# A change to a kernel

A Trainium2 kernel in raw Bass. Each change is traced through the code before it is run; then its result is given, and at the end why.

## The inputs

From the reference program:

~~~python
kernel_name = 'mk_gnn_resnorm_d4_gnn_r8_8b0f88'
~~~

The reference program's inputs, by name, type and shape:

~~~text
x: float32 [12500, 32]
src: int32 [212500]
dst: int32 [212500]
edge_attr_3: float32 [212500, 3]
L0_gnn_W1: float32 [32, 64]
L0_gnn_b1: float32 [64]
L0_gnn_W2: float32 [64, 64]
L0_gnn_b2: float32 [64]
L0_gnn_W3: float32 [64, 64]
L0_gnn_b3: float32 [64]
L0_gnn_W4: float32 [64, 32]
L0_gnn_b4: float32 [32]
L2_gnn_W1: float32 [64, 32, 32]
L2_gnn_R1: float32 [32, 32]
L2_gnn_b1: float32 [32]
L2_gnn_g1: float32 [32]
L2_gnn_be1: float32 [32]
L2_gnn_W2: float32 [64, 32, 32]
L2_gnn_R2: float32 [32, 32]
L2_gnn_b2: float32 [32]
L2_gnn_g2: float32 [32]
L2_gnn_be2: float32 [32]
L2_gnn_W3: float32 [64, 32, 32]
L2_gnn_R3: float32 [32, 32]
L2_gnn_b3: float32 [32]
L2_gnn_g3: float32 [32]
L2_gnn_be3: float32 [32]
L3_gnn_w: float32 [4, 32, 32]
L3_gnn_fc_w: float32 [1, 64]
L3_gnn_fc_b: float32 [1]
L3_gnn_bias: float32 [32]
~~~

## The kernel

This version passes the check below. Parts that the changes do not touch are left out, as marked.

~~~python
from contextlib import ExitStack
import concourse.bass as bass
from concourse import mybir
F32 = mybir.dt.float32
BF16 = mybir.dt.bfloat16
F16 = mybir.dt.float16
I32 = mybir.dt.int32
ALU = mybir.AluOpType
ACT = mybir.ActivationFunctionType
AX = mybir.AxisListType
P = 128
N = 12500
C = 32
HID = 64
NT = -(-N // P)
NP = NT * P
LAST_ROWS = N - (NT - 1) * P
E = 212500
G = 16
TW = 12
GW = 144
# ... lines 22 to 27 stand in the diff
HALVES = RING * TURNS
WIN = P
BT = 7
BN = BT * P
QT = P // C
# ... lines 33 to 35 left out
LINEAR = ["gin1", "gin2", "gcn1", "gcn2"]
LW = 12
DT = 832
DENSE = {"gin1": 416, "gin2": 640, "gcn1": DT, "gcn2": DT}
UNIT = {"gin1": 32, "gin2": 40, "gcn1": 32, "gcn2": 32}
NEAR_TURNS = {"gin1": 13, "gin2": 8, "gcn1": 13, "gcn2": 13}
UPT = 2
PIECES = {"gin1": 2, "gin2": 2, "gcn1": 3, "gcn2": 3}
STEPS = 8
SPLIT1 = 3 * C + 1
OCT = 8
HIS = 11
NCH = 9
CODES = NCH * HIS * LW
GROUP = NCH * HIS * LW * OCT
KS = 4
K12 = KS * KS
BASIS = KS + K12
STARTS = (0, 352, 704, 1056, 1408)
SIZES = (384, 384, 384, 384, 256)
MOST = max(SIZES)
SEAM = 8
HEADS = 4
SCAL = 2 * HEADS
L3ROW = C + SCAL
BIG = 1.0e30
TABLE_PARTS = ((0, 25), (25, 50), (50, 75), (75, NT))
PARTS = len(TABLE_PARTS)
# ... lines 64 to 67 left out
def chunk_halves(q):
    return STARTS[q] // G, SIZES[q] // G, sum(SIZES[:q]) // G
def near_halves(p):
    return (ET - DENSE.get(p, 0)) // G
class Signal:
    WAY = ["close"]
    def __init__(self, sem, plan, lead=0, wide=None):
        self.sem, self.lead = sem, lead
        self.plans = {"close": plan, "wide": plan if wide is None else wide}
        self.bases = {}
        for way, events in self.plans.items():
            n, self.bases[way] = 0, {}
            for phase in events:
                self.bases[way][phase] = n
                n += events[phase]
    @property
    def plan(self):
        return self.plans[self.WAY[0]]
    def events(self, phase):
        return self.plan[phase]
    def done(self, phase, k):
        return k + (self.bases[self.WAY[0]][phase] + self.lead + 1)
def build(nc, x, src_tile, dst_tile, dst_base, half_base, src_row, dst_ext, attr_tile, gW1, gb1, gW2, gb2, gW3, gb3,
          gW4, gb4, sW, sR, sb_, sg, sbe, aw, fc_w, fc_b, abias, out):
    ctx = ExitStack()
    with ctx:
        def sb(name, shape, dt=F32):
            return ctx.enter_context(nc.sbuf_tensor(name, shape, dt))
        def sem(name):
            return ctx.enter_context(nc.semaphore(name))
        tab_h = nc.dram_tensor("tab_h", [NP, HID], F32).ap()
        tabs = {n: nc.dram_tensor(f"tab_{n}", [NP, C], F32).ap() for n in ("gcn1", "gcn2", "sp1", "sp2", "sp3")}
        tab_att = nc.dram_tensor("tab_att", [NP, L3ROW], F32).ap()
        basis_d = nc.dram_tensor("basis_d", [P, ET * BASIS], F32).ap()
# ... lines 102 to 104 left out
        TABLE = {"gin1": x, "gin2": tab_h, "gcn1": tabs["gcn1"], "gcn2": tabs["gcn2"], "sp1": tabs["sp1"],
                 "sp2": tabs["sp2"], "sp3": tabs["sp3"], "collect": tab_att}
        ROW = {p: C for p in TABLE}
        ROW["gin2"], ROW["collect"] = HID, L3ROW
        PASSES = ["gin1", "gin2", "gcn1", "gcn2", "sp1", "sp2", "sp3", "collect", "apply"]
        SPLINE = ["sp1", "sp2", "sp3"]
# ... lines 111 to 113 left out
        nodes = sb("nodes", [P, SCAL * ET])
        yn = nodes[:, 0:NT * C].rearrange("p (t c) -> p t c", c=C)
        rn = nodes[:, NT * C:2 * NT * C].rearrange("p (t c) -> p t c", c=C)
        tb_at = SCAL * ET - NT * HID
        tb_h = nodes[:, tb_at:tb_at + NT * HID].rearrange("p (t c) -> p t c", c=HID)
# ... lines 119 to 124 stand in the diff
        loc = sb("loc", [P, ET + G])
        firsts_of = sb("firsts_of", [33, ET], I32)
        base = firsts_of[0:1, :]
        offs = firsts_of[32:33, :]
        code = xc_flat[:, 0:DT]
# ... lines 130 to 142 left out
        def piece(p, r):
            n = UNIT[p] // OCT * (GROUP // NCH)
            if p == "gin1":
                return pieces1[:, r * n // 2:(r + 1) * n // 2].bitcast(BF16).rearrange("p (g n) -> p g n", n=GROUP // NCH)
            return nodes[:, r * n // 2:(r + 1) * n // 2].bitcast(BF16).rearrange("p (g n) -> p g n", n=GROUP // NCH)
        tile_of = [nodes[:, b * SCAL * MOST:(b + 1) * SCAL * MOST].rearrange("p (c t) -> p c t", c=SCAL) for b in range(2)]
        seg_at = 2 * SCAL * MOST
        row_of = nodes[:, seg_at:seg_at + SCAL * MOST]
# ... lines 151 to 157 stand in the diff
        work = sb("work", [P, 11144])
        at = [0]
        def carve(words):
            at[0] += words
            assert at[0] <= 11144
            return work[:, at[0] - words:at[0]]
        carve(RING * G * C)
        bs = carve(2 * G * BASIS).rearrange("p (h t k) -> p h t k", h=2, k=BASIS)
# ... lines 166 to 171 left out
        at[0] = fork
        mom = carve(2 * K12 * (GW + TW)).rearrange("p (h k n) -> p h k n", h=2, k=K12)
        vb = carve(AHEAD * K12 * TW).rearrange("p (s k j) -> p s k j", s=AHEAD, k=K12)
        at[0] = fork
        oh_half = carve(2 * G * GW).rearrange("p (h t j) -> p h t j", h=2, j=GW)
        uh = carve(SUBS * SUB * P).rearrange("p (s t n) -> p s t n", s=SUBS, n=P)
        at[0] = RING * G * L3ROW
# ... lines 179 to 182 left out
        at[0] = RING * G * HID
        oh_rows = carve(2 * G * WIN).rearrange("p (h t j) -> p h t j", h=2, j=WIN)
        at[0] = RING * G * HID
        oh_near2 = carve(2 * G * LW).rearrange("p (h t j) -> p h t j", h=2, j=LW)
        near_fork = at[0]
        high_mid = carve(NT * HID).bitcast(BF16).rearrange("p (t c) -> p t c", c=2 * HID)
        at[0] = near_fork + 11 * P
        parts3g = carve(NT * 3 * C // 2).bitcast(BF16).rearrange("p (t c) -> p t c", c=3 * C)
        at[0] = 3 * G * (C + 4)
        oh_near1 = carve(2 * G * LW).rearrange("p (h t j) -> p h t j", h=2, j=LW)
        parts1 = carve(NT * (SPLIT1 + 1) // 2).bitcast(BF16).rearrange("p (t c) -> p t c", c=SPLIT1 + 1)
# ... lines 194 to 199 stand in the diff
        at[0] -= NT * C
        stats6 = carve(6 * C).rearrange("p (c s) -> p c s", s=6)
        spread = carve(5 * C).rearrange("p (s c) -> p s c", c=C)
        at[0] = 0
        cst = [carve(ET) for _ in range(2)]
# ... lines 205 to 216 left out
        attr = sb("attr", [P, 2, G, 3])
        hat = sb("hat", [P, G, 3, KS])
        bas = sb("bas", [P, 2, G, BASIS])
# ... lines 220 to 223 left out
        iota_f = sb("iota_f", [P, GW])
# ... lines 225 to 256 left out
        idx = sb("idx", [P, RING, G], I32)
# ... lines 258 to 263 left out
        ps = ctx.enter_context(nc.psum_tensor("ps", [P, 8, 512], F32))
# ... lines 265 to 267 left out
        near_basis = ps[:, 7, 0:2 * G * KS].rearrange("p (h t k) -> p h t k", h=2, k=KS)
        halves, subs = HALVES, HALVES * SUBS
        AGGREGATES = [p for p in PASSES if p != "collect"]
# ... lines 271 to 274 left out
        onehot_ready = Signal(sem("onehot_ready"), {**{p: near_halves(p) + 1 for p in LINEAR}, "apply": chunked},
                              wide={p: halves + (p in LINEAR) for p in AGGREGATES})
        sums_ready = Signal(sem("sums_ready"), {**near_subs, "apply": chunked * SUBS}, lead=RING * SUBS, wide=every)
        added = Signal(sem("added"), {p: SUB * near_subs[p] for p in LINEAR}, lead=2 * SUB,
                       wide={p: ET for p in AGGREGATES})
        u_ready = Signal(sem("u_ready"), {**made_u, "apply": chunked * SUBS}, lead=RING * SUBS, wide=made_u)
        ut_ps = Signal(sem("ut_ps"), {}, lead=2, wide={p: subs for p in SPLINE})
        ut_ready = Signal(sem("ut_ready"), {}, lead=2, wide={p: subs for p in SPLINE})
        z_ready = Signal(sem("z_ready"), {}, lead=4, wide={p: 2 * subs for p in SPLINE})
        y_ready = Signal(sem("y_ready"), {}, lead=4 * SUBS, wide={p: 2 * subs for p in SPLINE})
        msg_ready = Signal(sem("msg_ready"), {}, wide={p: 2 * subs for p in SPLINE})
        v_ready = Signal(sem("v_ready"), {p: ET for p in SPLINE}, lead=2 * G, wide={})
        mom_ps = Signal(sem("mom_ps"), {p: ET for p in SPLINE}, lead=8, wide={})
        mom_added = Signal(sem("mom_added"), {p: ET for p in SPLINE}, lead=8, wide={})
        mom_zero = Signal(sem("mom_zero"), {p: halves + 2 for p in SPLINE}, wide={})
        agg_ps = Signal(sem("agg_ps"), {p: halves + 1 for p in SPLINE}, lead=2, wide={})
        agg_added = Signal(sem("agg_added"), {**{p: halves + 1 for p in SPLINE}, "apply": chunked}, lead=2, wide={})
        lo_made = Signal(sem("lo_made"), {"gin1": DT // SUB}, wide={})
        code_made = Signal(sem("code_made"), {"gin1": DT}, wide={})
        built = Signal(sem("built"), {"gin1": DT}, lead=4, wide={})
        evicted = Signal(sem("evicted"), {"gin1": DT}, lead=2, wide={})
        units = {p: DENSE[p] // UNIT[p] for p in UNIT}
        adds = {p: UNIT[p] for p in UNIT}
        piece_used = Signal(sem("piece_used"), {p: units[p] * NCH for p in UNIT}, lead=3, wide={})
        unit_added = Signal(sem("unit_added"), {p: units[p] * adds[p] for p in UNIT}, lead=2 * max(adds.values()), wide={})
        src_in = sem("src_in")
        parts_ready = sem("parts_ready")
        acc_clear = sem("acc_clear")
        counts_out = [sem("counts_out0"), sem("counts_out1")]
        piece_in = [sem(f"piece_in{r}") for r in range(3)]
# ... lines 305 to 311 stand in the diff
        exp_asked, exp_done, alpha_made = sem("exp_asked"), sem("exp_done"), sem("alpha_made")
        scal_copied = Signal(sem("scal_copied"), {"collect": halves}, lead=RING)
        idx_in = [sem(f"idx_in{r}") for r in range(RING)]
        basis_in = [sem("basis_in0"), sem("basis_in1")]
        gathered = {p: [sem(f"got_{p}{r}") for r in range(RING)] for p in TABLE if p not in SPLINE}
        quarter_in = [[sem(f"quarter_in{r}{s}") for s in range(SUBS)] for r in range(RING)]
# ... lines 318 to 324 stand in the diff
        consts = sem("consts")
        loads = sem("loads")
        rw_clear = sem("rw_clear")
        xload = sem("xload")
# ... lines 329 to 335 left out
        stored = sem("stored")
# ... lines 337 to 340 left out
        hid_ready = Signal(sem("hid_ready"), {p: BLOCKS for p in HIDDEN}, lead=2)
        fm_ps = Signal(sem("fm_ps"), {"gin1": BLOCKS})
        out_ps = Signal(sem("out_ps"), {p: BLOCKS for p in NODE}, lead=2)
        out_done = Signal(sem("out_done"), {p: BLOCKS for p in NODE}, lead=4)
        fm_done = Signal(sem("fm_done"), {"gin1": BLOCKS}, lead=1)
# ... lines 346 to 348 left out
        turned_ps = Signal(sem("turned_ps"), {p: BLOCKS for p in TURNED}, lead=2)
        turned = Signal(sem("turned"), {p: BLOCKS for p in TURNED}, lead=2)
        proj_ps = Signal(sem("proj_ps"), {p: BLOCKS for p in PROJ}, lead=2)
        proj_done = Signal(sem("proj_done"), {p: BLOCKS for p in PROJ}, lead=2)
# ... lines 353 to 380 left out
        def ring_uses(p, close, r):
            n = 0
            for q in PASSES[:PASSES.index(p)]:
                ring = ring_of(q, close)
                n += (near_halves(q) if close else halves) // ring if r < ring else 0
            return n
# ... lines 387 to 401 left out
        def gin1_loads(o, b, first):
            place = {(max(o, 1), 3): [2 * o + 1], (o, 6): [2 * o + 2]}
            if first:
                place = {(4, 3): [0, 1], (5, 3): [2], (5, 6): [3], (6, 0): [4], (6, 3): [5], (6, 6): [6], (7, 0): [7],
# ... lines 406 to 414 left out
        def near_plan(p):
            hpt = near_halves(p) // NEAR_TURNS[p]
# ... lines 417 to 421 left out
        def hold(eng, name, s, value):
            eng.wait_ge(s, value)
            if name == "pool":
                eng.sem_inc(asked_pool, 1)
# ... lines 426 to 433 left out
        def rows(p, r):
            w = {"gin1": C + 4, "apply": L3ROW}.get(p) or ROW[p]
            return work[:, r * G * w:(r + 1) * G * w].rearrange("p (t c) -> p t c", c=w)
# ... lines 437 to 442 left out
        STORES = ["gin2", "gcn1", "gcn2", "sp1", "sp2", "sp3", "collect"]
# ... lines 444 to 464 left out
        def _(sp):
# ... lines 466 to 476 left out
            def index_loads(p, close=True):
                near, ring = close and p in UNIT, ring_of(p, close)
                turns, hpt = (NEAR_TURNS[p], near_halves(p) // NEAR_TURNS[p]) if near else (TURNS, RING)
                first = DENSE[p] if near else 0
                if near and p == "gin1":
                    def load_idx(i, j):
                        r, use = j % ring, (hpt // ring) * i + j // ring
                        if not (isinstance(use, int) and use == 0):
                            sp.wait_ge(gathered[p][r], use * (16 * G))
                        sp.dma_start(idx[:, r, :],
                                     src_tile[:, bass.ds((hpt * i + j) * G + first, G)]).then_inc(idx_in[r], 16)
# ... lines 488 to 495 left out
                with sp.Fori(0, turns) as i:
                    for j in range(hpt):
                        k, r, h = hpt * i + j, j % ring, j % 2
                        tile0 = k * G + first
                        use = (hpt // ring) * i + j // ring
                        if p != "apply":
                            half_landed(sp, "sp", p, r, use)
                            sp.dma_start(idx[:, r, :], src_tile[:, bass.ds(tile0, G)]).then_inc(idx_in[r], 16)
                        if p == "gin1":
                            sp.wait_ge(bas_ready.sem, bas_ready.done(p, k - 2))
# ... lines 506 to 515 stand in the diff
                            sp.wait_ge(u_ready.sem, u_ready.done(p, SUBS * (k - 2) + SUBS - 1))
                            sp.dma_start(rows(p, h).rearrange("p t c -> p (t c)"),
                                         edge_rows[:, bass.ds(tile0 * L3ROW, G * L3ROW)]).then_inc(rows_in[h], 16)
            sp.dma_start(src_i, src_tile[:, 0:DT]).then_inc(src_in, 16)
            def load_segments(q):
                n, e0 = SIZES[q], P * STARTS[q]
                flat_src = src_row.rearrange("p e -> (p e)")
                if q:
                    sp.wait_ge(alpha_made, q)
                for dst, src in ((dst_row, dst_ext[1 + e0:1 + e0 + P * n]), (before_row, dst_ext[e0:e0 + P * n]),
                                 (after_row, dst_ext[2 + e0:2 + e0 + P * n]), (self_row, flat_src[e0:e0 + P * n])):
                    sp.dma_start(dst[:, 0:n].bitcast(I32), src.rearrange("(p e) -> p e", p=P)).then_inc(seg_in, 16)
            def load_rows(q, j):
                first, n, before = chunk_halves(q)
                k, m = first + j, before + j
                sp.wait_ge(u_ready.sem, u_ready.done("apply", SUBS * (m - 2) + SUBS - 1))
                sp.wait_ge(rows_out[k % RING], 16 * (k // RING + 1))
                sp.dma_start(weigh_in[:, m % 2, :, :].rearrange("p t c -> p (t c)"),
                             edge_rows[:, k * (G * L3ROW):(k + 1) * (G * L3ROW)]).then_inc(rows_in[m % 2], 16)
            def collect_in_chunks():
                sp.dma_start(xc_flat[:, 0:ET].bitcast(I32), dst_tile).then_inc(near_in, 16)
# ... lines 537 to 565 stand in the diff
                sp.dma_start(cnt_d.unsqueeze(0), acc[C:C + 1, 0:NP]).then_inc(cnt_out, 16)
                sp.wait_ge(cnt_out, 16)
# ... lines 568 to 576 stand in the diff
                    if p == "collect":
                        for dst, src in ((t1, dst_ext[1:1 + P * ET]), (pen_f, dst_ext[0:P * ET]),
# ... lines 579 to 585 stand in the diff
                        sp.wait_ge(rows_out[r], 16 * TURNS)
                    sp.wait_ge(table_ready, PARTS * (len(STORES) + 1))
                    index_loads("apply", close)
                sp.wait_ge(table_ready, PARTS * (len(STORES) + (1 if close else 2)))
                full = NT - 1
# ... lines 591 to 596 left out
        def _(pool):
# ... lines 598 to 608 left out
            def gathers(p, close=True):
                near, ring = close and p in UNIT, ring_of(p, close)
                turns, hpt = (NEAR_TURNS[p], near_halves(p) // NEAR_TURNS[p]) if near else (TURNS, RING)
                if near and p != "gin1":
                    before = LINEAR[LINEAR.index(p) - 1]
                    for b in range(BLOCKS):
                        cols = slice(b * BN, (b + 1) * BN if b < BLOCKS - 1 else NP + WIN)
                        hold(pool, "pool", out_ps.sem, out_ps.done(before, b))
                        if p == "gin2":
                            pool.memset(acc[HID:P, cols], 0.0).then_inc(acc_clear, 1)
                        else:
                            pool.memset(acc[C:2 * C, cols], 0.0)
                            pool.memset(acc[2 * C:3 * C, cols], 0.0).then_inc(acc_clear, 1)
                if p != "gin1":
# ... lines 623 to 644 stand in the diff
            two_ways(pool, rest)
        @block.tensor
        def _(pe):
            lead_in(pe, "pe")
            asked = [0]
# ... lines 650 to 653 left out
            def window_sums(p, k, h, s, rhs_row):
# ... lines 655 to 660 left out
                last.then_inc(sums_ready.sem, 1)
            def turns_of_rows(p, k, s):
                g = SUBS * k + s
                hold(pe, "pe", u_ready.sem, u_ready.done(p, g))
# ... lines 665 to 707 left out
                pe.wait_ge(added.sem, added.done(p, SUB * (g - (1 if p == "gin1" else 2)) + SUB - 1))
# ... lines 709 to 717 left out
                pe.wait_ge(evicted.sem, evicted.done("gin1", n - 2))
# ... lines 719 to 736 left out
            def near_gin1(p):
                hpt = near_halves(p) // NEAR_TURNS[p]
# ... lines 739 to 743 left out
                def turn_(i, first=False):
                    for o in range(STEPS):
                        for x, (j, s) in enumerate(gin1_subs(o)):
                            k, h, r = hpt * i + j, j % 2, j % 3
                            if s == 0:
                                hold(pe, "pe", onehot_ready.sem, onehot_ready.done(p, k))
                                hold(pe, "pe", gathered[p][r], ((hpt // 3) * i + (j // 3 + 1)) * (16 * G))
                            near_sums(p, k, h, s, lambda q: rows(p, r)[:, s * SUB + q, 0:acc_rows(p)])
                            for b in range(3 * x, min(3 * x + 3, OCT)):
                                build_counts(OCT * (STEPS * i + o) + b, b)
                            c = gin1_chunk(o, x, first)
                            if c is not None:
                                dense(i, c)
# ... lines 757 to 943 left out
                    pe.wait_ge(evicted.sem, evicted.done("gin1", DT - 1))
# ... lines 945 to 973 left out
        def _(act):
# ... lines 975 to 1014 left out
            def store_basis():
                with act.Fori(0, HALVES // 2) as i:
                    for h in range(2):
                        k = 2 * i + h
                        act.wait_ge(bas_ready.sem, bas_ready.done("gin1", k))
                        act.dma_start(basis_d[:, bass.ds(k * (G * BASIS), G * BASIS)],
                                      bas[:, h, :, :].rearrange("p t k -> p (t k)")).then_inc(bas_out[h], 16)
            def store_counts():
                def load_piece(unit, c):
                    before = NCH * unit + (c - (2 if c >= 2 else 2 * c + 1))
                    hold(act, "act", piece_used.sem, piece_used.done("gin1", before))
                    if c == 0:
                        for h in range(2):
# ... lines 1028 to 1036 stand in the diff
                        out_ = staged_counts[:, h, :].rearrange("p (q m t w) -> p q m t w", q=3, t=OCT, w=LW)
                        for b in range(OCT):
                            hold(act, "act", built.sem, built.done("gin1", OCT * k + b))
                            if b == 0:
                                hold(act, "act", counts_out[h], 16 * (STEPS // 2) * i + 16 * (o // 2 + 1))
# ... lines 1042 to 1053 stand in the diff
                        act.dma_start(counts_d[bass.ds(k, 1), :, :, :].rearrange("g c p n -> p (g c) n"),
                                      staged_counts[:, h, :].rearrange("p (c n) -> p c n", c=NCH)).then_inc(counts_out[h], 16)
# ... lines 1056 to 1063 stand in the diff
                    turn_(2 * i + 2)
                turn_(NEAR_TURNS["gin1"] - 2)
                turn_(NEAR_TURNS["gin1"] - 1, last=True)
            def load_counts(p):
                groups, npr = UNIT[p] // OCT, PIECES[p]
                with act.Fori(0, NEAR_TURNS[p]) as i:
                    for c in range(UPT * NCH):
                        u, ch = divmod(c, NCH)
                        hold(act, "act", piece_used.sem, piece_used.done(p, UPT * NCH * i + (c - npr)))
# ... lines 1073 to 1094 left out
            def collect():
# ... lines 1096 to 1104 left out
            def collect_in_chunks():
                def keep(k):
# ... lines 1107 to 1110 left out
                    for q in range(len(STARTS)):
                        first, n, _ = chunk_halves(q)
# ... lines 1113 to 1126 left out
                late = {}
# ... lines 1128 to 1192 left out
        def _(dve):
# ... lines 1194 to 1197 left out
            def link(ins):
                count[0] += 1
                ins.then_inc(chain, 1)
                dve.wait_ge(chain, count[0])
            class TurnLink:
                def __init__(self, i, n):
                    self.i, self.n, self.k = i, n, 0
                def __call__(self, ins):
                    self.k += 1
                    assert self.k <= self.n
                    ins.then_inc(turn_chain, 1)
                    dve.wait_ge(turn_chain, self.i * self.n + (turn_base[0] + self.k))
                def close(self, turns):
                    assert self.k == self.n
                    turn_base[0] += self.n * turns
# ... lines 1213 to 1324 left out
            def make_basis(tl, i, h):
                hold(dve, "dve", attr_in[h], (i + 1) * 16)
                hold(dve, "dve", bas_out[h], i * 16)
                a = attr[:, h, :, :]
                link_ = tl
                link_(v.tensor_scalar(a, a, float(KS - 1), float(KS - 1), ALU.mult, ALU.min))
                flat_hat = hat[:, :, :, :].rearrange("p t d k -> p (t d) k")
                link_(v.scalar_tensor_tensor(flat_hat, a.rearrange("p t d -> p (t d)").unsqueeze(2).broadcast_to([P, 3 * G, KS]),
                                             0.0, iota_f[:, 0:KS].unsqueeze(1).broadcast_to([P, 3 * G, KS]),
                                             ALU.max, ALU.subtract))
                link_(v.scalar_tensor_tensor(flat_hat, flat_hat, -1.0, flat_hat, ALU.mult, ALU.min))
                link_(v.tensor_scalar(flat_hat, flat_hat, 1.0, 0.0, ALU.add, ALU.max))
                v.tensor_copy(bas[:, h, :, 0:KS], hat[:, :, 0, :])
                v.tensor_tensor(bas[:, h, :, KS:].rearrange("p t (a b) -> p t a b", b=KS),
                                hat[:, :, 2, :].unsqueeze(3).broadcast_to([P, G, KS, KS]),
                                hat[:, :, 1, :].unsqueeze(2).broadcast_to([P, G, KS, KS]), ALU.mult).then_inc(bas_ready.sem, 1)
# ... lines 1341 to 1345 left out
            def one_hots_ahead(p, k, h, s):
                hold(dve, "dve", sums_ready.sem, sums_ready.done(p, SUBS * (k - 2) + s))
                tiles = slice(s * SUB, (s + 1) * SUB)
                ins = v.tensor_tensor(oh_rows[:, h, tiles, :], iota_f[:, 0:WIN].unsqueeze(1).broadcast_to([P, SUB, WIN]),
# ... lines 1350 to 1377 left out
            def messages(p, k, h, s, half, tl):
# ... lines 1379 to 1385 left out
                v.tensor_reduce(msg[:, s % 2, 2 * half:2 * half + 2, :],
                                zb[:, half, :, :, :].rearrange("p t k c -> p t c k"),
                                axis=AX.X, op=ALU.add).then_inc(msg_ready.sem, 1)
            def edge_pass(p):
# ... lines 1390 to 1392 left out
                with dve.Fori(0, TURNS) as i:
                    tl = TurnLink(i, 4 * RING) if p == "gin1" else None
# ... lines 1395 to 1429 left out
            def near_one_hots(p, k, h):
                hold(dve, "dve", sums_ready.sem, sums_ready.done(p, SUBS * (k - 2) + SUBS - 1))
# ... lines 1432 to 1437 left out
            def add_near(p, k, s, firsts):
                m, g = acc_rows(p), SUBS * k + s
                hold(dve, "dve", sums_ready.sem, sums_ready.done(p, g))
# ... lines 1441 to 1445 left out
            def code_one_hots(n, b):
                if b % SUB == 0:
                    hold(dve, "dve", built.sem, built.done("gin1", n - SUB - 1))
                    for q in range(SUB):
                        ins = v.tensor_scalar(lo_oh[:, (b // SUB) % 2, q, :], code_iota[:, 0:P],
                                              src_lo[:, bass.ds(n + q, 1)], None, ALU.is_equal)
                    ins.then_inc(lo_made.sem, 1)
                hold(dve, "dve", built.sem, built.done("gin1", n - 4))
                v.tensor_scalar(code_oh[:, b % 4, :], code_iota, code[:, bass.ds(n, 1)], None,
# ... lines 1455 to 1472 stand in the diff
                            if s == 0:
                                near_one_hots(p, k + 1, (j + 1) % 2)
                            if x < 2:
                                code_one_hots(n + 4 + 2 * x, 4 + 2 * x)
                                code_one_hots(n + 5 + 2 * x, 5 + 2 * x)
                        if not (last and o == STEPS - 1):
                            for b in range(4):
                                code_one_hots(n + OCT + b, b)
                        if not first and o >= STEPS - OCTS + 1:
                            add_octs(i, [o - (STEPS - OCTS + 1)], n_added + 3 * SUB)
                    if first:
                        add_octs(0, list(range(OCTS - 1)), SUB * SUBS * hpt)
                    if last:
                        add_octs(i, [OCTS - 1], SUB * SUBS * hpt * (i + 1))
                OCTS, turns = UNIT[p] // OCT, NEAR_TURNS[p]
# ... lines 1488 to 1505 stand in the diff
                for t0 in (oct_ * OCT for oct_ in octs):
                    firsts = firsts_from(unit * UNIT[p] + t0, OCT)
                    for t in range(OCT):
                        for e, (m, bank, from_) in enumerate(sides):
# ... lines 1510 to 1515 left out
            def near_pass(p):
                hpt, steps = near_plan(p)
                turns = NEAR_TURNS[p]
# ... lines 1519 to 1523 left out
                def turn_(i, first=False):
                    n_added = 0
                    for (u, ch), subs_ in steps:
                        if 1 <= ch <= UNIT[p] // OCT and not (first and u == 0):
                            add_octs(UPT * i + (u - 1), (u - 1) % UPT, [ch - 1], SUB * (SUBS * hpt * i + n_added))
                        for j, s in subs_:
                            k = hpt * i + j
                            add_near(p, k, s, firsts_from(k * G + (s * SUB + DENSE[p]), SUB))
                            if s == 0:
                                near_one_hots(p, k + 1, (j + 1) % 2)
                            n_added += 1
                dve.wait_ge(acc_clear, BLOCKS * list(UNIT).index(p))
# ... lines 1536 to 1540 left out
            def split_rows(p):
# ... lines 1542 to 1545 left out
                elif p == "gin2":
                    dve.wait_ge(stored, 16 * PARTS)
# ... lines 1548 to 1552 left out
                link(v.tensor_tensor(left, src, high, ALU.subtract))
                link(v.tensor_copy(mid, left))
                link(v.tensor_tensor(lo, left, mid, ALU.subtract))
                dve.sem_inc(parts_ready, 1)
            def moments(p):
                def close_one_hots(k, h):
# ... lines 1559 to 1571 stand in the diff
                                    oh_close[:, h, t:t + 2, :].unsqueeze(2).broadcast_to([P, 2, K12, TW]),
                                    ALU.mult).then_inc(v_ready.sem, 2)
                def add_moments(k, h, t, at_):
                    n = G * k + t
                    if t % 2 == 0:
# ... lines 1577 to 1587 left out
                def turn_(i, last):
                    for r in range(RING):
                        k, h, after = RING * i + r, r % 2, (r + 1) % RING
                        more = not (last and r == RING - 1)
                        if more:
                            close_one_hots(k + 1, 1 - h)
                        dve.load(regs, offs[0:1, bass.ds(k * G, G)])
                        places = [dve.snap(r, min_val=0, max_val=GW - 1) for r in regs]
                        hold(dve, "dve", mom_zero.sem, mom_zero.done(p, k + 1))
                        for t in range(G):
                            add_moments(k, h, t, places[t])
                            pair = t + AHEAD - 1
                            if t % 2 == 1 and pair < G:
                                one_hot_basis(k, h, pair)
                            elif t % 2 == 1 and more:
                                one_hot_basis(k + 1, 1 - h, pair - G)
                            s = t // SUB
                            if t % SUB == SUB - 1 and s + 2 < SUBS:
# ... lines 1606 to 1617 stand in the diff
                    one_hot_basis(0, 0, t)
                with dve.Fori(0, TURNS - 1) as i:
                    turn_(i, False)
                turn_(TURNS - 1, True)
                add_aggregate(HALVES, 0)
            def places_in_half():
                near = xc_flat[:, 0:ET].bitcast(I32)
# ... lines 1625 to 1631 left out
            def half_sums(p, q):
                first, n, before = chunk_halves(q)
                def add_half(j, h, to_node):
                    m = j + before
                    hold(dve, "dve", sums_ready.sem, sums_ready.done(p, SUBS * m + SUBS - 1))
# ... lines 1637 to 1639 left out
                def weigh(j, h, uses):
                    m = j + before
                    hold(dve, "dve", sums_ready.sem, sums_ready.done(p, SUBS * (m - 2) + SUBS - 1))
# ... lines 1643 to 1722 left out
            def attention_chunk(q):
                n = SIZES[q]
                dst, before, after, selfs, own, dstf = (a[:, 0:n] for a in (dst_row, before_row, after_row, self_row,
# ... lines 1726 to 1817 left out
                    dve.wait_ge(unit_added.sem, unit_added.done("gin1", unit_added.events("gin1") - 1))
# ... lines 1819 to 1822 left out
                dve.wait_ge(added.sem, added.done("gin1", added.events("gin1") - 1))
# ... lines 1824 to 1834 left out
                dve.wait_ge(fm_done.sem, fm_done.done("gin1", BLOCKS - 1))
# ... lines 1836 to 1890 left out
                    dve.wait_ge(scal_copied.sem, scal_copied.done("collect", halves - 1))
# ... lines 1892 to 1909 left out
    x, src, dst, attr = (np.asarray(a) for a in (x, src, dst, edge_attr_3))
# ... lines 1911 to 1917 left out
        "src_tile": src_pad.reshape(ET, P).T,
# ... lines 1919 to 1923 left out
        "attr_tile": attr_pad.reshape(ET, P, 3).transpose(1, 0, 2).reshape(P, ET * 3),
# ... lines 1925 to 1941 left out
~~~

## The check

Each version is built for the chip and then run in the instruction-level simulator with its race detector on. The run must end, and the outputs must be finite and agree with the reference within bounds. A version can fail by a data race, a semaphore race, a deadlock, NaN or inf, wrong values, a read of memory that it has not written, or a refusal by the build. The simulator fills memory that was never written with NaN and refuses most reads of bytes that still belong to an earlier tile. The race detector takes semaphore waits and drains, with what follows from them, as order. Queue order serves between TensorE's matmuls and transposes, except in the row-tile case below; on another engine it does not order a compute instruction's write after an earlier compute instruction's read, whatever the distance. It also counts as data races, when nothing orders them, two engines on one PSUM bank and 32-partition quadrant, reads included; two matmuls from different row tiles of one tiling mode into one bank and quadrant; and two Pool instructions in which different Q7 cores both read or both write the same 16 partitions, the cores being counted from each operand's start partition. A wait on an engine's compute instruction covers its earlier compute instructions. Most reads of SBUF or PSUM bytes last written under another tensor's name are refused, padding included.

## Change 1, to the kernel above

~~~diff
--- before.py
+++ after.py
@@ -22,6 +22,7 @@
 SUB = 4
 SUBS = G // SUB
 AHEAD = 8
+BASIS_AT = (0, 2, 4, 6)
 ET = 1664
 RING = 4
 TURNS = ET // (RING * G)
@@ -119,6 +120,8 @@
         tb = nodes[:, tb_at:tb_at + NT * C].rearrange("p (t c) -> p t c", c=C)
         tb_att = nodes[:, tb_at:tb_at + NT * L3ROW].rearrange("p (t c) -> p t c", c=L3ROW)
         tilech = nodes[:, :].rearrange("p (c t) -> p c t", c=SCAL)
+        all_src = nodes[:, (SCAL - 1) * ET:].bitcast(I32)
+        all_attr = nodes[:, (SCAL - 4) * ET:(SCAL - 1) * ET]
         xn = sb("xn", [P, NT, C])
         xc_flat = sb("xc", [P, NT * C])
         xc = xc_flat[:, :].rearrange("p (t c) -> p t c", c=C)
@@ -151,7 +154,9 @@
         seg_of = nodes[:, seg_at + SCAL * MOST:seg_at + (SCAL + HEADS) * MOST]
         seg_at += (SCAL + HEADS) * MOST
         dst_row, before_row = nodes[:, seg_at:seg_at + MOST], nodes[:, seg_at + MOST:seg_at + 2 * MOST]
-        assert seg_at + 2 * MOST <= SCAL * ET
+        assert seg_at + 2 * MOST <= (SCAL - 1) * ET
+        assert max(2 * NT * C, PIECES["gcn1"] * UNIT["gcn1"] // OCT * GROUP // NCH // 2) <= (SCAL - 4) * ET
+        assert tb_at + NT * L3ROW <= (SCAL - 1) * ET
         free_at = ET + HALVES
         self_row, own_row, dst_f = (xc_flat[:, free_at + j * MOST:free_at + (j + 1) * MOST] for j in range(3))
         assert free_at + 3 * MOST <= NT * C
@@ -194,6 +199,7 @@
         pieces1 = carve(2 * 4 * GROUP // NCH // 2)
         at[0] = 0
         hid = carve(2 * BN).rearrange("p (h n) -> p h n", h=2)
+        at[0] = max(at[0], RING * G * C)
         xt = carve(2 * BN).rearrange("p (h n) -> p h n", h=2)
         stn = carve(2 * BT * C).rearrange("p (h t c) -> p h t c", h=2, c=C)
         sq = carve(NT * C).rearrange("p (t c) -> p t c", c=C)
@@ -305,7 +311,10 @@
         far_known = sem("far_known")
         close_made = sem("close_made")
         basis_made = Signal(sem("basis_made"), {p: halves for p in SPLINE}, wide={})
+        hat_step = Signal(sem("hat_step"), {p: 3 * halves for p in SPLINE}, wide={})
         near_in = sem("near_in")
+        all_src_in = sem("all_src_in")
+        all_attr_in = sem("all_attr_in")
         near_made = sem("near_made")
         rows_turned_ps, rows_turned = sem("rows_turned_ps"), sem("rows_turned")
         tiles_turned_ps = sem("tiles_turned_ps")
@@ -318,7 +327,7 @@
         rows_in = [sem("rows_in0"), sem("rows_in1")]
         rows_out = [sem(f"rows_out{r}") for r in range(RING)]
         attr_in = [sem("attr_in0"), sem("attr_in1")]
-        bas_ready = Signal(sem("bas_ready"), {"gin1": halves}, lead=2)
+        bas_ready = Signal(sem("bas_ready"), {}, lead=2, wide={"gin1": halves})
         turn_chain = sem("turn_chain")
         bas_out = [sem("bas_out0"), sem("bas_out1")]
         asked_pool = sem("asked_pool")
@@ -506,10 +515,7 @@
                             sp.dma_start(attr[:, h, :, :].rearrange("p t d -> p (t d)"),
                                          attr_tile[:, bass.ds(tile0 * 3, G * 3)]).then_inc(attr_in[h], 16)
                         if p in SPLINE:
-                            if close:
-                                sp.wait_ge(v_ready.sem, v_ready.done(p, G * (k - 2) + G - 1))
-                            else:
-                                sp.wait_ge(y_ready.sem, y_ready.done(p, 2 * SUBS * (k - 2) + 2 * SUBS - 1))
+                            sp.wait_ge(y_ready.sem, y_ready.done(p, 2 * SUBS * (k - 2) + 2 * SUBS - 1))
                             sp.dma_start(bs[:, h, :, :].rearrange("p t k -> p (t k)"),
                                          basis_d[:, bass.ds(tile0 * BASIS, G * BASIS)]).then_inc(basis_in[h], 16)
                         if p == "apply":
@@ -537,29 +543,12 @@
                 sp.dma_start(xc_flat[:, ET:ET + HALVES].bitcast(I32),
                              half_base.broadcast_to([P, HALVES])).then_inc(near_in, 16)
                 load_segments(0)
-                for k in range(HALVES):
-                    r, use = k % RING, k // RING
-                    if use:
-                        sp.wait_ge(gathered["collect"][r], use * (16 * G))
-                    sp.dma_start(idx[:, r, :], src_tile[:, k * G:(k + 1) * G]).then_inc(idx_in[r], 16)
-                    for q in range(len(STARTS) - 1):
-                        first, n, _ = chunk_halves(q)
-                        late = k - (first + n) - 8
-                        if 0 <= late < n // 2:
-                            load_rows(q, 2 * late)
-                            load_rows(q, 2 * late + 1)
-                        if late == n // 2:
+                for q in range(len(STARTS)):
+                    n = chunk_halves(q)[1]
+                    for j in range(n):
+                        load_rows(q, j)
+                        if j == 1 and q < len(STARTS) - 1:
                             load_segments(q + 1)
-                q = len(STARTS) - 1
-                for q_ in range(q):
-                    first, n, _ = chunk_halves(q_)
-                    late = max(0, HALVES - (first + n) - 8)
-                    for j in range(2 * late, n):
-                        load_rows(q_, j)
-                    if late <= n // 2:
-                        load_segments(q_ + 1)
-                for j in range(chunk_halves(q)[1]):
-                    load_rows(q, j)
             def rest(close):
                 index_loads("gin1", close)
                 sp.wait_ge(counted, 1)
@@ -568,9 +557,13 @@
                 sp.dma_start(cnt_rows[:, :], cnt_d.rearrange("(t p) -> t p", p=P)).then_inc(cnt_in, 16)
                 for p in PASSES[1:-1]:
                     store_table(p)
-                    if p == "sp1":
+                    if p == "sp1" and not close:
                         for h in range(2):
                             sp.wait_ge(bas_out[h], 16 * (HALVES // 2))
+                    if p == "gcn2" and close:
+                        sp.wait_ge(parts_ready, len(UNIT))
+                        sp.wait_ge(stored, 16 * PARTS * (STORES.index(p) + 1))
+                        sp.dma_start(all_attr, attr_tile).then_inc(all_attr_in, 16)
                     if p == "collect" and close:
                         collect_in_chunks()
                         continue
@@ -579,7 +572,11 @@
                                          (pen_b, dst_ext[2:2 + P * ET])):
                             sp.dma_start(dst.bitcast(I32), src.rearrange("(p e) -> p e", p=P)).then_inc(seg_in, 16)
                         sp.dma_start(pen_self.bitcast(I32), src_row).then_inc(seg_in, 16)
-                    index_loads(p, close)
+                    if not close or p == "gin2":
+                        index_loads(p, close)
+                    if p == "gin2" and close:
+                        sp.wait_ge(parts_ready, 2)
+                        sp.dma_start(all_src, src_tile).then_inc(all_src_in, 16)
                 if not close:
                     sp.wait_ge(scal_copied.sem, scal_copied.done("collect", halves - 1))
                     for r in range(RING):
@@ -623,22 +620,31 @@
                     hold(pool, "pool", stored, 16 * PARTS * (STORES.index(p) + 1))
                 else:
                     hold(pool, "pool", ones_set, 1)
+                def half(k, r, use, held):
+                    if p in SPLINE:
+                        hold(pool, "pool", u_ready.sem, u_ready.done(p, SUBS * (k - RING) + SUBS - 1))
+                    elif p == "collect":
+                        hold(pool, "pool", scal_copied.sem, scal_copied.done(p, k - RING))
+                        hold(pool, "pool", rows_out[r], 16 * use)
+                    else:
+                        hold(pool, "pool", sums_ready.sem, sums_ready.done(p, SUBS * (k - ring) + SUBS - 1))
+                    if not held:
+                        hold(pool, "pool", idx_in[r], (use + 1) * 16 + 16 * ring_uses(p, close, r))
+                    for t in range(G):
+                        tile = (DENSE[p] if near else 0) + k * G + t if held else 0
+                        place = all_src[:, tile:tile + 1] if held else idx[:, r, t:t + 1]
+                        pool.indirect_dma_start(
+                            out=rows(p, r)[:, t, 0:ROW[p]], out_offset=None, in_=TABLE[p],
+                            in_offset=bass.IndirectOffsetOnAxis(ap=place, axis=0),
+                        ).then_inc(quarter_in[r][t // SUB] if p in SPLINE else gathered[p][r], 16)
+                if close and p not in ("gin1", "gin2"):
+                    hold(pool, "pool", all_src_in, 16)
+                    for k in range(near_halves(p) if near else HALVES):
+                        half(k, k % ring, k // ring, True)
+                    return
                 with pool.Fori(0, turns) as i:
                     for j in range(hpt):
-                        k, r, use = hpt * i + j, j % ring, (hpt // ring) * i + j // ring
-                        if p in SPLINE:
-                            hold(pool, "pool", u_ready.sem, u_ready.done(p, SUBS * (k - RING) + SUBS - 1))
-                        elif p == "collect":
-                            hold(pool, "pool", scal_copied.sem, scal_copied.done(p, k - RING))
-                            hold(pool, "pool", rows_out[r], 16 * use)
-                        else:
-                            hold(pool, "pool", sums_ready.sem, sums_ready.done(p, SUBS * (k - ring) + SUBS - 1))
-                        hold(pool, "pool", idx_in[r], (use + 1) * 16 + 16 * ring_uses(p, close, r))
-                        for t in range(G):
-                            pool.indirect_dma_start(
-                                out=rows(p, r)[:, t, 0:ROW[p]], out_offset=None, in_=TABLE[p],
-                                in_offset=bass.IndirectOffsetOnAxis(ap=idx[:, r, t:t + 1], axis=0),
-                            ).then_inc(quarter_in[r][t // SUB] if p in SPLINE else gathered[p][r], 16)
+                        half(hpt * i + j, j % ring, (hpt // ring) * i + j // ring, False)
             def rest(close):
                 for p in PASSES[:-1]:
                     gathers(p, close)
@@ -1028,9 +1034,6 @@
                             act.wait_ge(counts_out[h], 32 * unit + 16 * 3)
                     act.dma_start(piece("gin1", c % 2),
                                   counts_d[bass.ds(unit * 4, 4), c, :, :].rearrange("g p n -> p g n")).then_inc(piece_in[c % 2], 16)
-                def load_attributes(k, h):
-                    act.dma_start(attr[:, h, :, :].rearrange("p t d -> p (t d)"),
-                                  attr_tile[:, bass.ds(k * (G * 3), G * 3)]).then_inc(attr_in[h], 16)
                 def turn_(i, first=False, last=False):
                     for o in range(STEPS):
                         k, h = STEPS * i + o, o % 2
@@ -1042,12 +1045,6 @@
                             nc.scalar.activation(out_[:, :, :, b, :],
                                                  ps[:, 3 * (b % 2):3 * (b % 2) + 3, 0:CODES // 3]
                                                  .rearrange("p q (m w) -> p q m w", w=LW), ACT.Copy).then_inc(evicted.sem, 1)
-                            if b == 4:
-                                act.wait_ge(bas_ready.sem, bas_ready.done("gin1", k))
-                                act.dma_start(basis_d[:, bass.ds(k * (G * BASIS), G * BASIS)],
-                                              bas[:, h, :, :].rearrange("p t k -> p (t k)")).then_inc(bas_out[h], 16)
-                                if not (last and o >= STEPS - 2):
-                                    load_attributes(k + 2, h)
                             for c in gin1_loads(o, b, first):
                                 load_piece(i, c)
                         act.wait_ge(evicted.sem, evicted.done("gin1", OCT * k + OCT - 1))
@@ -1056,8 +1053,6 @@
                     if not last:
                         for c in range(2):
                             load_piece(i + 1, c)
-                for h in range(2):
-                    load_attributes(h, h)
                 turn_(0, first=True)
                 with act.Fori(0, NEAR_TURNS["gin1"] // 2 - 1) as i:
                     turn_(2 * i + 1)
@@ -1455,18 +1450,16 @@
                                 ALU.is_equal).then_inc(code_made.sem, 1)
             def near_gin1(p):
                 hpt = near_halves(p) // NEAR_TURNS[p]
-                tl_base = turn_base[0]
                 def add_octs(unit, octs, n_added):
                     dve.wait_ge(added.sem, added.done(p, n_added - 1))
                     add_unit(p, unit, [(SPLIT1, 7, 0)], octs)
                     dve.wait_ge(unit_added.sem, unit_added.done(p, adds[p] * unit + OCT * (octs[-1] + 1) - 1))
-                def turn_(i, tl, first=False, last=False):
+                def turn_(i, first=False, last=False):
                     for o in range(STEPS):
                         n, n_added = OCT * (STEPS * i + o), SUB * SUBS * hpt * i + 3 * SUB * o
                         if o == 0 and not first:
                             add_octs(i - 1, [OCTS - 1], n_added)
                         firsts = firsts_from(n_added + DENSE[p], 3 * SUB)
-                        make_basis(tl, (STEPS // 2) * i + o // 2, o % 2)
                         for x, (j, s) in enumerate(gin1_subs(o)):
                             k = hpt * i + j
                             add_near(p, k, s, firsts[SUB * x:SUB * (x + 1)])
@@ -1488,18 +1481,12 @@
                 near_one_hots(p, 0, 0)
                 for b in range(4):
                     code_one_hots(b, b)
-                tl = TurnLink(0, 4 * STEPS)
-                turn_(0, tl, first=True)
-                tl.close(1)
+                turn_(0, first=True)
                 with dve.Fori(0, turns // 2 - 1) as i:
-                    for half in range(2):
-                        tl = TurnLink(2 * i + half, 4 * STEPS)
-                        turn_(2 * i + (1 + half), tl)
-                tl.close(turns - 3)
-                for i in (turns - 2, turns - 1):
-                    tl = TurnLink(0, 4 * STEPS)
-                    turn_(i, tl, last=i == turns - 1)
-                    tl.close(1)
+                    turn_(2 * i + 1)
+                    turn_(2 * i + 2)
+                turn_(turns - 2)
+                turn_(turns - 1, last=True)
             def add_unit(p, unit, sides, octs=None):
                 octs = range(UNIT[p] // OCT) if octs is None else octs
                 hold(dve, "dve", piece_used.sem, piece_used.done(p, NCH * unit + (NCH - 1)))
@@ -1559,13 +1546,31 @@
                     v.tensor_tensor(oh_close[:, h, :, :], iota_f[:, 0:TW].unsqueeze(1).broadcast_to([P, G, TW]),
                                     loc[:, bass.ds(k * G, G)].unsqueeze(2).broadcast_to([P, G, TW]),
                                     ALU.is_equal).then_inc(close_made, 1)
-                def rows_here(i, r):
-                    hold(dve, "dve", basis_in[r % 2], (2 * i + (r // 2 + 1)) * 16 + 16 * (HALVES // 2) * SPLINE.index(p))
-                    v.tensor_copy(near_basis[:, r % 2, :, :], bs[:, r % 2, :, 0:KS]).then_inc(basis_made.sem, 1)
-                    dve.wait_ge(basis_made.sem, basis_made.done(p, RING * i + r))
+                def basis_step(k, h, step):
+                    if step:
+                        dve.wait_ge(hat_step.sem, hat_step.done(p, 3 * k + step - 1))
+                    flat_hat = hat[:, :, :, :].rearrange("p t d k -> p (t d) k")
+                    if step == 0:
+                        a = all_attr[:, bass.ds(k * (3 * G), 3 * G)]
+                        ins = v.scalar_tensor_tensor(flat_hat, a.unsqueeze(2).broadcast_to([P, 3 * G, KS]), 0.0,
+                                                     iota_f[:, 0:KS].unsqueeze(1).broadcast_to([P, 3 * G, KS]),
+                                                     ALU.max, ALU.subtract)
+                    elif step == 1:
+                        ins = v.scalar_tensor_tensor(flat_hat, flat_hat, -1.0, flat_hat, ALU.mult, ALU.min)
+                    elif step == 2:
+                        ins = v.tensor_scalar(flat_hat, flat_hat, 1.0, 0.0, ALU.add, ALU.max)
+                    else:
+                        v.tensor_copy(near_basis[:, h, :, :], hat[:, :, 0, :])
+                        v.tensor_tensor(bs[:, h, :, KS:].rearrange("p t (a b) -> p t a b", b=KS),
+                                        hat[:, :, 2, :].unsqueeze(3).broadcast_to([P, G, KS, KS]),
+                                        hat[:, :, 1, :].unsqueeze(2).broadcast_to([P, G, KS, KS]),
+                                        ALU.mult).then_inc(basis_made.sem, 1)
+                        return
+                    ins.then_inc(hat_step.sem, 1)
                 def one_hot_basis(k, h, t):
                     if t == 0:
                         hold(dve, "dve", close_made, k + (1 + halves * SPLINE.index(p)))
+                        dve.wait_ge(basis_made.sem, basis_made.done(p, k))
                     hold(dve, "dve", mom_ps.sem, mom_ps.done(p, G * k + t + 1 - AHEAD))
                     v.tensor_tensor(vb[:, t % AHEAD:t % AHEAD + 2, :, :],
                                     bs[:, h, t:t + 2, KS:].unsqueeze(3).broadcast_to([P, 2, K12, TW]),
@@ -1606,12 +1611,17 @@
                                 weight_rows(p, k, h, r, s + 2, close=True, uses=i + 1)
                             elif t % SUB == SUB - 1 and more:
                                 weight_rows(p, k + 1, 1 - h, after, s + 2 - SUBS, close=True, uses=i + (1 + (r + 1) // RING))
-                            if t == G - AHEAD - 2 and more:
-                                rows_here(i + (r + 1) // RING, after)
+                            if t in BASIS_AT and more:
+                                basis_step(k + 1, 1 - h, BASIS_AT.index(t))
                             if t == G - 2:
                                 add_aggregate(k, h)
                 close_one_hots(0, 0)
-                rows_here(0, 0)
+                if p == "sp1":
+                    dve.wait_ge(all_attr_in, 16)
+                    link(v.tensor_scalar(all_attr, all_attr, float(KS - 1), float(KS - 1), ALU.mult, ALU.min))
+                for step in range(4):
+                    basis_step(0, 0, step)
+                dve.wait_ge(basis_made.sem, basis_made.done(p, 0))
                 weight_rows(p, 0, 0, 0, 0, close=True, uses=1)
                 weight_rows(p, 0, 0, 0, 1, close=True, uses=1)
                 for t in range(0, AHEAD, 2):
~~~

### Trace

1. The hunks, in order.
- `BASIS_AT = (0, 2, 4, 6)`.
- Views `all_src` and `all_attr` on `nodes`, with three asserts.
- - `xt` moves up to at least column RING*G*C of `work`, and `stn`, `sq`, `stats6` and `spread` follow.
- New semaphores are `hat_step`, `all_src_in` and `all_attr_in`. `bas_ready` has events only in the wide way.
- SP: the close spline load of `bs` goes; `collect_in_chunks` loses its `idx` loads and gets a new order. `all_src` is loaded at gin2 and `all_attr` at gcn2, and `index_loads` runs close only for gin1 and gin2.
- Pool: the helper `half`, with unrolled gathers indexed from `all_src`.
- ACT: attribute loads and basis stores leave close gin1.
- - DVE: `make_basis` leaves close gin1. `basis_step` replaces `rows_here`, using `hat`, `bs` and `near_basis` (PSUM bank 7).

2. Columns of `nodes`. SCAL*ET = 8*1664 = 13312. `all_src` is 11648..13312 (1664 words) and `all_attr` is 6656..11648 (4992 = 3*1664). NT = 98, so `yn` and `rn` end at 6272. The gcn pieces take 3*4*1056/2 = 6336 and the gin2 pieces 2*5*1056/2 = 5280. `tb_at` = 13312-6272 = 7040, so `tb` is 7040..10176, `tb_att` ends at 10960 and `tb_h` ends at 13312. Segments: `seg_at` is 6144, then 6144+12*384 = 10752, plus 768 gives 11520. All three asserts hold. The real overlaps include `tb_h` with `all_src` and `all_attr`, and `tb`, `tb_att` and the segments with `all_attr`.

3. Does the `all_src` load overwrite a live `tb_h`? SP waits `parts_ready` >= 2. DVE raises it by `dve.sem_inc(parts_ready, 1)` after linked instructions, and for gin2 it first did `dve.wait_ge(stored, 16 * PARTS)`. The store and the split's reads are therefore both finished. Where `lo` of gin2 lives is left out. In the printed carves, later close tables end at 10960 and collect data at 11520, so the indices survive through collect. `tilech` spans everything, but its users are left out.

4. Does the `all_attr` load meet `tb`? It waits `parts_ready` 4 and `stored` 16*4*3 = 192, which is the gcn2 table fully in DRAM. The gcn2 pieces stay below 6336. The source of the sp1, sp2 and sp3 tables sits in left-out lines; if it were `tb`, the attributes would be lost. The wait on exactly the gcn2 store fits a `tb` last used there, with the sp tables coming from elsewhere, but this is not shown. `tb_att` and the segments come after sp3, when the attributes are dead.

5. Can SP block? At gin2 it issues `index_loads` first and only then waits for `parts_ready` 2, so the gin2 gathers are fed. At gcn2 it waits on DVE's split, which needs nothing later from SP. No cycle shows.

6. Gather indices. `tile = (DENSE[p] if near else 0) + k * G + t if held else 0` parses as the whole sum when held. gcn1: k=0 gives 832, and the last k=51, t=15 gives 832+816+15 = 1663. Spline: k=103 gives 1663. Both are in bounds. The slot was `j % ring` and is now `k % ring`. For gcn, hpt = 52/13 = 4; for the splines it is RING = 4. So k=5 gives slot 1, use 1, as before with a ring of 4. `hold(pool, "pool", all_src_in, 16)` comes before the first read, and the full 16 means landed, as the Trainium skill's DMA page states. `ring_uses` is called only when `not held`, so gin2 counts after gin1 as before.

7. Slot reuse without `idx_in`. Row slots are still guarded by `u_ready`, `sums_ready`, or `scal_copied` with `rows_out`, and by `stored` at pass start. The removed wait guarded only `idx`, which held gathers no longer read. `hold` raises `asked_pool` fewer times.

8. Basis arithmetic. Once, at sp1, `all_attr` becomes min(3a, 3), linked. Step 0 forms max(a,0)-iota on [P,48,4], step 1 gives -|x|, step 2 gives max(1+x,0), and step 3 copies dimension 0 and multiplies dimension 2 by dimension 1. This matches `make_basis`, and the column order t*3+d matches `attr_tile`. The scaling is under `if p == "sp1"`, so it is not repeated.

9. Does each step wait for its input? `hat_step` gets 3 events per half. For k=0, step 1 waits event 0, step 2 event 1 and step 3 event 2. For k=103, step 3 waits 3*103+2 = 311, the last of 312. The sp2 base is 312. `basis_made` gets one event per half. Counts agree.

10. Is the basis ready before use? In half k the steps for k+1 follow t=0,2,4,6. At t=9, pair = 16, so `one_hot_basis(k + 1, 1 - h, 0)` waits `basis_made.done(p, k+1)`. `weight_rows(k + 1, ..., 0)` comes at t=11, after that wait. The first half has its own wait before `weight_rows`. The last half has `more` false and makes nothing further.

11. Write after read on DVE, where queue order does not count. Step 3 for k+1 writes `bs` and `near_basis` slot 1-h, last read for k-1. Those reads end by t=7 of half k-1 (pair 14, sub 3). Step 3 waits for step 2, issued at t=4 of half k, and a wait covers the engine's earlier instructions. `hat` is rewritten at t=0 of half k+1; its last readers were the step 3 pair, covered by the `basis_made` wait at t=9 of half k. Across passes the same wait stands before sp2's step 0. All of this closes.

12. `bs[:, h, :, 0:KS]` is no longer written in the close way. `one_hot_basis` reads `KS:`. `weight_rows` is left out; `near_basis` exists to hold those four values and was copied for this loop alone, so a direct read of `bs` there is unlikely. The PSUM write keeps its old place after t=6 (G-AHEAD-2 = 6), fp32, legal for DVE.

13. `work`. `hid` ends at 1792 and `xt` is now 2048..3840, `stn` to 4288, `sq` to 7424, below 11144. `xt` leaves the spline row slots 0..2048 and still covers `bs` at 2048..2688. DVE's write of `bs` follows its node-phase work, which rests on PE's block results. `stn` now reaches `oh_near2` at 4096, but `sq` from 4032 already did. The waits are left out.

14. Close gin1. The removed ACT loads and stores pair with the removed `make_basis` and the now wide-only `bas_out` wait. `bas_ready.done("gin1", ...)` would be a KeyError in the close way; its printed users are `store_basis` and the p == "gin1" line in the Fori of `index_loads`. The close branch ahead of that loop is partly left out, as is the call of `store_basis`. DVE keeps no `TurnLink` there, so `turn_base` stays consistent.

15. Collect. `load_rows(0,0)` and `load_rows(0,1)` run, then `load_segments(1)` waits `alpha_made` 1. Attention 0 needs only segments 0, already loaded. `load_rows(0,2)` would wait for row 0 weighed anyway, which needs the alphas. `load_rows(1,1)` waits for the last row of chunk 0, weighed without segments 2. No deadlock appears.

16. Did the old SP order shield `tile_of` from chunk 2? Chunk 2 starts at half 44. The old order loaded `idx` for 44 when only row 21 of chunk 0 was known weighed, and `load_segments(1)` came after it. With that order gone, an explicit wait in ACT's left-out lines must carry the protection. Segment rows may now be rewritten during chunk q's sums. `alpha_made` marks the end of the attention that reads them, as far as printed.

17. Weighing: the counts, orders and bounds printed all close. The riskiest new access is DVE's write of `bs` and `near_basis` for k+1 while half k runs, closed by `dve.wait_ge(hat_step.sem, ...)` and by the `basis_made` wait in `one_hot_basis`. What remains is the unseen source of the spline tables and the unseen users of `nodes`. The forecast is a pass.

Verdict before the run: it passes the check (chance of passing: 75 in 100).

### Result

The version passed the check. It also gave the right result on a Trainium2 chip.

## Why change 1 passed

A near version failed with a data race:

~~~text
RaceCondition: Single-core race (core 0)
WRITE(work) without proper synchronization with prior op READ(work) which is PE instruction #16763, but this WRITE is only synchronized with PE instructions through #16710. The current op is SDMA packets on SWDGE queue 0 (qPoolDynamic) engines 0,1,2,3,4,5,6,7,8,9,10,11,12,13,14,15 (#3992 on engine 0).
Prior Instruction I-35935 :  PE Matmult wait:S[proj_done]>=R[PE_tmp_35932] out=[dt.float32@ps_set+2048:[[4096, 128], [1, 128]]] in=[dt.float32@rw_set:[[384, 128], [1, 128]], dt.float32@work_set+1792:[[11144, 128], [1, 128]]] start_tensor_calc=True stop_tensor_calc=True tile_size=(128, 128) tile_position=(0, 0) 
[cut]
~~~

From that version to this one:

~~~diff
--- before.py
+++ after.py
@@ -200,4 +200,5 @@
         at[0] = 0
         hid = carve(2 * BN).rearrange("p (h n) -> p h n", h=2)
+        at[0] = max(at[0], RING * G * C)
         xt = carve(2 * BN).rearrange("p (h n) -> p h n", h=2)
         stn = carve(2 * BT * C).rearrange("p (h t c) -> p h t c", h=2, c=C)
~~~

The easiest place to break was the first row gathers after the node phase, because rows and `xt` share `work`. `hid` takes 2*896 = 1792 words. Without `at[0] = max(at[0], RING * G * C)`, `xt` starts at 1792, inside slot 3 of the 32-wide rows (1536..2048). The near run shows this: PE instruction I-35935 reads `work_set+1792`, 128 columns, and a `qPoolDynamic` DMA write is ordered with PE only through #16710, not #16763. The message names neither pass nor slot; a slot 3 gather of a spline pass is likely.

Before the change the overlap was there too. What protected it was likely SP's order. In a spline pass `sp.wait_ge(v_ready.sem, v_ready.done(p, G * (k - 2) + G - 1))` at k=2 preceded the `idx` load of k=3, and Pool waited `idx_in[3]`. DVE was then already in the pass, past its node phase. The change drops that load and both waits; `stored` evidently does not cover these projection reads.

With the line, `xt` starts at 2048, so those gathers cannot touch it. `bs` (2048..2688) does lie under `xt`, but it is now written by DVE in the moments pass. The deciding rule, from the message and the code, is that a write must be synchronized with the prior read of the same bytes.

The trace in hindsight. Step 13 decided it: it saw that `xt` leaves slots 0..2048, but not that a race hung on this. Step 7 is false: "The removed wait guarded only `idx`". It also carried SP's `v_ready` wait to Pool before the slot 3 gather. Step 17 named the `bs` write as riskiest; the near run puts the danger at the row gathers. The numbers in steps 2, 6, 13 and 16 recount correctly. Steps 3, 4, 12, 13, 14 and 16 leaned on left-out lines. The pass settles for the checked run the doubts on the spline table source, `weight_rows`, `bas_ready` in the close way and the collect tiles.

To carry over. When index loads and their waits are removed from a gather path, list every order those waits carried through the loading engine, and check each gather slot against scratch carved over the same columns that another engine read last.
